# A change to a kernel

A Trainium2 kernel in Tile. Each change is traced through the code before it is run; then its result is given, and at the end why.

## The inputs

From the reference program:

~~~python
kernel_name = 'mk_conv_preact_d2_conv_nchw512_769f76'
~~~

The reference program's inputs, by name, type and shape:

~~~text
x: float32 [2, 512, 64, 64]
L0_conv_dw_w: float32 [512, 1, 3, 3]
L0_conv_dw_b: float32 [512]
L0_conv_ln_g: float32 [512]
L0_conv_ln_b: float32 [512]
L0_conv_off_w: float32 [512, 288]
L0_conv_off_b: float32 [288]
L0_conv_mask_w: float32 [512, 144]
L0_conv_mask_b: float32 [144]
L0_conv_in_w: float32 [512, 512]
L0_conv_in_b: float32 [512]
L0_conv_out_w: float32 [512, 512]
L0_conv_out_b: float32 [512]
L1_conv_Wq: float32 [64, 512]
L1_conv_Wk: float32 [64, 512]
L1_conv_Wv: float32 [512, 512]
L1_conv_align_w: float32 [64]
L1_conv_Wfc: float32 [512, 512]
L1_conv_bfc: float32 [512]
L1_conv_gamma: float32 [512]
L1_conv_beta: float32 [512]
~~~

## The kernel

This version passes the check below. Parts that the changes do not touch are left out, as marked.

~~~python
from collections import deque
from contextlib import ExitStack
import concourse.bass as bass
import concourse.tile as tile
from concourse import mybir
from concourse.masks import make_identity
from concourse._compat import with_exitstack
F32 = mybir.dt.float32
I32 = mybir.dt.int32
AF = mybir.ActivationFunctionType
ALU = mybir.AluOpType
AX = mybir.AxisListType
PSUM = bass.MemoryType.PSUM
DRAM = bass.MemoryType.DRAM
P = 128
NB = 2
C = 512
KB = C // P
H = W = 64
S = H * W
WP = W + 2
NPOS = WP * WP
XPL = 4420
G = 16
CG = C // G
NP = 9
GP = G * NP
CH = 512
NCH = S // CH
ROWS = CH // W
NT = S // P
NQ = NPOS // P
QLAST = NQ * P
CORNERS = (0, 1, WP, WP + 1)
DQ = 64
RND = 12582912.0
EPS = 1e-5
@with_exitstack
def general_path(ctx: ExitStack, tc: tile.TileContext, t_in: dict, out: bass.AP):
# ... lines 40 to 42 left out
    const = ctx.enter_context(tc.tile_pool(name="const", bufs=1))
    dram = ctx.enter_context(tc.tile_pool(name="dram", bufs=1, space=DRAM))
    tables = [dram.tile([NPOS * G, 4 * CG], F32, name=f"table{n}") for n in range(NB)]
    x1_d = [dram.tile([NCH, P, KB, CH], F32, name=f"x1_{n}") for n in range(NB)]
    c0_d = dram.tile([NCH, P, KB, CH], F32, name="c0")
    def load(name, shape, src=None, pool=const):
        t = pool.tile(shape, F32, name=f"{name}_sb")
        nc.sync.dma_start(t, t_in[name] if src is None else src)
        return t
    def load_w(name, cols, pool):
        return load(name, [P, KB, cols], t_in[name].rearrange("(kb p) m -> p kb m", p=P), pool)
    gmat = load("gmat", [P, P])
    ident = const.tile([P, P], F32, name="ident")
    make_identity(nc, ident)
    eps = const.tile([P, 1], F32, name="eps")
    nc.vector.memset(eps, EPS)
    stats2 = [const.tile([P, KB, NCH, 6], F32, name=f"stats2_{n}") for n in range(NB)]
    def group_norm(mv, k, small, psum):
        p1 = psum.tile([P, CH], F32, tag="st", name="gn_p1")
        nc.tensor.matmul(p1[:, : 2 * k], gmat, mv.rearrange("p k s -> p (k s)"), start=True, stop=True)
        gm = small.tile([P, k, 2], F32, name=f"gn_gm{k}")
        nc.vector.tensor_copy(gm.rearrange("p k s -> p (k s)"), p1[:, : 2 * k])
        d = small.tile([P, k], F32, name=f"gn_d{k}")
        nc.vector.tensor_sub(d, mv[:, :, 0], gm[:, :, 0])
        nc.vector.tensor_mul(d, d, d)
        p2 = psum.tile([P, CH], F32, tag="st", name="gn_p2")
        nc.tensor.matmul(p2[:, :k], gmat, d, start=True, stop=True)
        var = small.tile([P, k], F32, name=f"gn_var{k}")
        nc.vector.tensor_add(var, gm[:, :, 1], p2[:, :k])
        nc.scalar.activation(var, var, AF.Sqrt, bias=eps)
        sc = small.tile([P, k], F32, name=f"gn_sc{k}")
        nc.vector.reciprocal(sc, var)
        bi = small.tile([P, k], F32, name=f"gn_bi{k}")
        nc.vector.scalar_tensor_tensor(bi, gm[:, :, 0], -1.0, sc, ALU.mult, ALU.mult)
        return sc, bi
    with ExitStack() as l0:
        wp = l0.enter_context(tc.tile_pool(name="l0w", bufs=1))
        big = l0.enter_context(tc.tile_pool(name="l0big", bufs=4))
        cv = l0.enter_context(tc.tile_pool(name="l0conv", bufs=2))
        gp = l0.enter_context(tc.tile_pool(name="l0gather", bufs=4))
        sm = l0.enter_context(tc.tile_pool(name="l0small", bufs=2))
        ps = l0.enter_context(tc.tile_pool(name="l0ps", bufs=2, space=PSUM))
        xp = wp.tile([P, KB, XPL], F32, name="xp")
        for kb in range(KB):
# ... lines 87 to 90 left out
        in_w = load_w("L0_conv_in_w", C, wp)
# ... lines 92 to 104 left out
        ones = wp.tile([P, P], F32, name="ones_c")
        nc.vector.memset(ones, 1.0 / C)
        def build_table(n):
            for kb in range(KB):
                raw = []
                st = sm.tile([P, 8, 6], F32, name="gn_st")
                for h in range(2):
                    t = big.tile([P, S // 2], F32, tag="big", name="xraw")
# ... lines 113 to 116 left out
                mv = sm.tile([P, 1, 2], F32, name="gn_mv")
# ... lines 118 to 128 left out
            if QLAST < NPOS:
                z = sm.tile([(NPOS - QLAST) * G, 4 * CG], F32, name="zeros")
                nc.vector.memset(z, 0.0)
                nc.sync.dma_start(rows[QLAST * G :, :], z)
            for k in range(NQ):
                quad = big.tile([P, G, 4, CG], F32, tag="big", name="quad")
                for j, d in enumerate(CORNERS):
                    pq = ps.tile([P, C], F32, tag="mm", bufs=4, name="pq")
# ... lines 137 to 152 left out
        def features(n, ch):
            a = cv.tile([P, KB, CH], F32, tag="conv", name="conv")
# ... lines 155 to 166 left out
            def mean_over_c(src):
                p = ps.tile([P, CH], F32, tag="st", name="p_mean")
                for kb in range(KB):
                    nc.tensor.matmul(p, ones, src[:, kb, :], start=(kb == 0), stop=(kb == KB - 1))
                return p
            mu = mean_over_c(a)
            nc.vector.tensor_sub(a, a, mu.unsqueeze(1).to_broadcast([P, KB, CH]))
            f = cv.tile([P, KB, CH], F32, tag="feat", name="feat")
# ... lines 175 to 177 left out
            rstd = sm.tile([P, CH], F32, name="rstd", bufs=1)
# ... lines 179 to 190 left out
        def sampling(n, t):
            f = feats[n, t // 4]
            cols = slice((t % 4) * P, (t % 4 + 1) * P)
            po = ps.tile([P, C], F32, tag="mm", bufs=4, name="po")
# ... lines 195 to 198 left out
            xy = sm.tile([P, 2 * GP], F32, name="xy")
# ... lines 200 to 203 left out
            m = sm.tile([P, G, NP], F32, name="m")
# ... lines 205 to 207 left out
            r = sm.tile([P, 2 * GP], F32, name="r")
# ... lines 209 to 211 left out
            pos = sm.tile([P, GP], F32, name="pos", bufs=1)
            nc.vector.scalar_tensor_tensor(pos, r[:, GP:], float(WP), r[:, :GP], ALU.mult, ALU.add)
            idx = sm.tile([P, GP], I32, name="idx")
            nc.vector.scalar_tensor_tensor(idx, pos, float(G), gidx, ALU.mult, ALU.add)
            yield
            sx = sm.tile([P, G], F32, name="sx")
# ... lines 218 to 224 left out
            wt = sm.tile([P, GP, 4], F32, name="wt")
            lo = sm.tile([P, GP], F32, name="lo", bufs=1)
            hi = sm.tile([P, GP], F32, name="hi", bufs=1)
# ... lines 228 to 235 left out
        urgent, lazy = deque(), deque()
        def step(queue):
            while queue:
                try:
                    next(queue[0])
                    return
                except StopIteration:
                    queue.popleft()
        def drain(queue):
            while queue:
                step(queue)
# ... lines 247 to 250 left out
        for n in range(NB):
            for t in range(NT):
                ch, sub = divmod(t, 4)
                if sub == 0:
                    res = big.tile([P, KB, CH], F32, tag="big", name="res")
                    nc.sync.dma_start(res, x_v[n, :, :, ch * CH : (ch + 1) * CH])
                    dT = big.tile([P, KB, CH], F32, tag="big", name="dT")
# ... lines 258 to 265 left out
                acc = sm.tile([P, G, CG], F32, name="acc")
                for g in range(G):
                    v = gp.tile([P, NP, 4 * CG], F32, name="v")
# ... lines 269 to 282 left out
                pt = ps.tile([P, KB, P], F32, tag="tr", name="p_tr")
# ... lines 284 to 286 left out
                if sub == 3:
                    for cb in range(KB):
                        py = ps.tile([P, C], F32, tag="mm", bufs=4, name="py")
# ... lines 290 to 304 left out
    with ExitStack() as l1:
        xc = l1.enter_context(tc.tile_pool(name="xc", bufs=10))
        bnp = l1.enter_context(tc.tile_pool(name="bnp", bufs=1))
        gamma = load("L1_conv_gamma", [P, KB], None, bnp)
        beta = load("L1_conv_beta", [P, KB], None, bnp)
        bst = bnp.tile([P, KB, NB * NCH, 6], F32, name="bst")
        last = []
        with ExitStack() as at:
            aw = at.enter_context(tc.tile_pool(name="l1w", bufs=1))
            kv = at.enter_context(tc.tile_pool(name="l1kv", bufs=1))
            wk2 = at.enter_context(tc.tile_pool(name="l1work", bufs=2))
            ps = at.enter_context(tc.tile_pool(name="l1ps", bufs=2, space=PSUM))
# ... lines 317 to 321 left out
            ones = aw.tile([P, P], F32, name="ones_k")
            nc.vector.memset(ones, 1.0)
            nmz = aw.tile([P, 4, DQ + 1], F32, name="nmz")
            nc.vector.memset(nmz, 0.0)
            wv = xc.tile([P, KB, C], F32, tag="xc", name="wv")
            nc.sync.dma_start(wv, t_in["L1_conv_Wv"].rearrange("(kb p) m -> p kb m", p=P))
            wc = aw.tile([P, KB, C], F32, name="wc")
            for cb in range(KB):
                pw = ps.tile([P, C], F32, tag="mm", name="pw")
# ... lines 331 to 336 left out
            for n in range(NB):
                mv = wk2.tile([P, KB, 2], F32, name="mv2")
# ... lines 339 to 341 left out
                kT = kv.tile([DQ + 1, S], F32, name="kT")
                nc.vector.memset(kT[DQ : DQ + 1, :], 1.0)
                vt = kv.tile([P, S // P, C], F32, name="vt")
                xs = []
                for ch in range(NCH):
                    xt = xc.tile([P, KB, CH], F32, tag="xc", name="xt")
# ... lines 348 to 354 left out
                    pk = ps.tile([P, CH], F32, tag="mm", name="pk")
# ... lines 356 to 360 left out
                    for sub in range(4):
                        pv = ps.tile([P, C], F32, tag="av", bufs=4, name="pv")
# ... lines 363 to 368 left out
                def queries(qb):
                    pq = ps.tile([P, CH], F32, tag="mm", name="pq")
# ... lines 371 to 374 left out
                    q = wk2.tile([DQ + 1, CH], F32, name="q")
                    nc.scalar.activation(q[:DQ, :], pq[:DQ, :], AF.Tanh)
                    nc.vector.tensor_scalar(q[:DQ, :], q[:DQ, :], al, None, ALU.mult)
                    mx = wk2.tile([P, 4, NCH], F32, name="mx")
                    for qi in range(4):
                        for j in range(NCH):
                            pm = ps.tile([P, CH], F32, tag="mm", name="pm")
# ... lines 382 to 387 left out
                    pn = ps.tile([P, CH], F32, tag="mm", name="pn")
# ... lines 389 to 393 left out
                for qb in range(NCH):
                    qn = queries(qb + 1) if qb + 1 < NCH else None
                    av = [ps.tile([P, CH], F32, tag="av", bufs=4, name=f"av{cb}") for cb in range(KB)]
                    tot = wk2.tile([P, CH], F32, name="tot", bufs=1)
                    def probs(kt):
                        pS = ps.tile([P, CH], F32, tag="st", name="pS")
                        nc.tensor.matmul(pS, kT[:, kt * P : (kt + 1) * P], q, start=True, stop=True)
                        e = wk2.tile([P, CH], F32, name="e", bufs=3)
                        nc.scalar.activation(e, pS, AF.Exp)
                        if kt == 0:
                            nc.vector.tensor_copy(tot, e)
                        else:
                            nc.vector.tensor_add(tot, tot, e)
                        return e
# ... lines 408 to 416 left out
                    pr = ps.tile([P, CH], F32, tag="mm", name="pr")
                    nc.tensor.matmul(pr, ones, tot, start=True, stop=True)
                    rin = wk2.tile([P, CH], F32, name="rin", bufs=1)
                    nc.vector.reciprocal(rin, pr)
                    ct = xc.tile([P, KB, CH], F32, tag="xc", name="ct")
                    for cb in range(KB):
                        nc.vector.tensor_mul(ct[:, cb, :], av[cb], rin)
                        pf = ps.tile([P, CH], F32, tag="mm", name="pf")
# ... lines 425 to 438 left out
        fin = l1.enter_context(tc.tile_pool(name="fin", bufs=4))
        bmv = bnp.tile([P, KB, 2], F32, name="bmv")
        for kb in range(KB):
            nc.vector.bn_aggr(bmv[:, kb, :], bst[:, kb, :, :].rearrange("p a b -> p (a b)"))
        bsc = bnp.tile([P, KB], F32, name="bsc")
# ... lines 444 to 446 left out
        bsh = bnp.tile([P, KB], F32, name="bsh")
        nc.vector.tensor_mul(bsh, bmv[:, :, 0], bsc)
        nc.vector.tensor_sub(bsh, beta, bsh)
        for n in reversed(range(NB)):
            for ch in range(NCH):
                xr = fin.tile([P, KB, CH], F32, name="xr")
                nc.sync.dma_start(xr, x1_d[n][ch])
                if n + 1 < NB:
                    ct = fin.tile([P, KB, CH], F32, name="cr")
# ... lines 456 to 465 left out
WIN = W + 4
PR, PC = 4, 8
SY, SX = PR + 4, PC + 4
SN = SY * SX
PX = W // PC
SEL0 = (PR - 1) * SX + PC - 1
NW = 25
NSEQ = NB * NCH
SUM_MAX = 1e20
SCORE_MAX = 40.0
@with_exitstack
def kernel_body(ctx: ExitStack, tc: tile.TileContext, t_in: dict, out: bass.AP):
    nc = tc.nc
    keep = ctx.enter_context(tc.tile_pool(name="keep", bufs=1))
    far = keep.tile([P, NSEQ], F32, name="far")
    sums = keep.tile([P, 2, 4 * G], F32, name="sums")
    nc.vector.memset(sums, 0.0)
    al = keep.tile([DQ, 2], F32, name="al_f")
# ... lines 484 to 487 left out
    with tc.tile_pool(name="flag", bufs=1) as fp, tc.tile_pool(name="flagps", bufs=1, space=PSUM) as fps:
        ident = fp.tile([P, P], F32, name="ident_f")
        make_identity(nc, ident)
        om1 = fp.tile([P, 1], F32, name="om1")
        nc.vector.tensor_reduce(om1, far, AX.X, ALU.max)
        nc.vector.tensor_scalar(om1, om1, 0.0, 2.0, ALU.is_gt, ALU.mult)
        sm1 = fp.tile([P, 1], F32, name="sm1")
# ... lines 495 to 497 left out
        pt = fps.tile([1, P], F32, name="pt_f")
        nc.tensor.transpose(pt, om1, ident)
        om2 = fp.tile([1, 1], F32, name="om2")
        nc.vector.tensor_reduce(om2, pt, AX.X, ALU.max)
        pa = fps.tile([1, 1], F32, name="pa_f")
        nc.tensor.matmul(pa, al[:, 1:2], al[:, 0:1], start=True, stop=True)
        nc.vector.tensor_max(om2, om2, pa)
        beyond = keep.tile([1, 1], I32, name="beyond")
# ... lines 506 to 511 left out
def window_path(ctx: ExitStack, tc: tile.TileContext, t_in: dict, out: bass.AP, far: bass.AP, sums: bass.AP):
# ... lines 513 to 515 left out
    const = ctx.enter_context(tc.tile_pool(name="wconst", bufs=1))
    dram = ctx.enter_context(tc.tile_pool(name="wdram", bufs=1, space=DRAM))
    x1_d = [dram.tile([NCH, P, KB, CH], F32, name=f"wx1_{n}") for n in range(NB)]
    c0_d = dram.tile([NCH, P, KB, CH], F32, name="wc0")
    wc_d = dram.tile([P, KB, C], F32, name="wvfc")
    v_d = [[dram.tile([P, 7, C // 2], F32, name=f"wv{n}_{k}") for k in range(S // P // 2)] for n in range(NB)]
    def load(name, shape, src=None, pool=const, **kw):
        t = pool.tile(shape, F32, name=f"{name}_sb", **kw)
        nc.sync.dma_start(t, t_in[name] if src is None else src)
        return t
    def load_w(name, cols, pool, **kw):
        return load(name, [P, KB, cols], t_in[name].rearrange("(kb p) m -> p kb m", p=P), pool, **kw)
    gmat = load("gmat", [P, P])
    ident = const.tile([P, P], F32, name="ident")
    make_identity(nc, ident)
    eps = const.tile([P, 1], F32, name="eps")
    nc.vector.memset(eps, EPS)
    stats2 = [const.tile([P, KB, NCH, 6], F32, name=f"stats2_{n}") for n in range(NB)]
    def group_norm_steps(mv, k, small, psum, result):
        p1 = psum.tile([P, CH], F32, tag="mm", name="gn_p1")
        nc.tensor.matmul(p1[:, : 2 * k], gmat, mv.rearrange("p k s -> p (k s)"), start=True, stop=True)
        yield
        gm = small.tile([P, k, 2], F32, name=f"gn_gm{k}")
        nc.vector.tensor_copy(gm.rearrange("p k s -> p (k s)"), p1[:, : 2 * k])
        d = small.tile([P, k], F32, name=f"gn_d{k}")
        nc.vector.tensor_sub(d, mv[:, :, 0], gm[:, :, 0])
        nc.vector.tensor_mul(d, d, d)
        yield
        p2 = psum.tile([P, CH], F32, tag="mm", name="gn_p2")
        nc.tensor.matmul(p2[:, :k], gmat, d, start=True, stop=True)
        yield
        var = small.tile([P, k], F32, name=f"gn_var{k}")
        nc.vector.tensor_add(var, gm[:, :, 1], p2[:, :k])
        nc.scalar.activation(var, var, AF.Sqrt, bias=eps)
        yield
        sc = small.tile([P, k], F32, name=f"gn_sc{k}")
        nc.vector.reciprocal(sc, var)
        bi = small.tile([P, k], F32, name=f"gn_bi{k}")
        nc.vector.scalar_tensor_tensor(bi, gm[:, :, 0], -1.0, sc, ALU.mult, ALU.mult)
        result += [sc, bi]
    def group_norm(mv, k, small, psum):
        result = []
        for _ in group_norm_steps(mv, k, small, psum, result):
            pass
        return result
    with ExitStack() as l0:
        wp = l0.enter_context(tc.tile_pool(name="w0w", bufs=1))
        io = l0.enter_context(tc.tile_pool(name="w0io", bufs=1))
        cv = l0.enter_context(tc.tile_pool(name="w0conv", bufs=1))
        sm = l0.enter_context(tc.tile_pool(name="w0small", bufs=1))
        ps = l0.enter_context(tc.tile_pool(name="w0ps", bufs=4, space=PSUM))
        xt_d = [dram.tile([WIN, WIN, C], F32, name=f"xt_{n}") for n in range(NB)]
        xn = wp.tile([P, KB, ROWS + 2, W], F32, name="xn")
        bt = wp.tile([P, G, 2 * PX, PR * PC], F32, name="bt")
        awT = wp.tile([P, G, P], F32, name="awT")
        img = [bt.rearrange("p g q d -> p (g q d)")[:, h * S : (h + 1) * S] for h in range(2)]
        img += [
            io.tile([P, PX, C], F32, tag="patch", name=f"img{h}", bufs=2).rearrange("p q c -> p (q c)") for h in range(2)
        ]
        for kb in range(KB):
            for h in range(2):
                eng = nc.sync if h else nc.scalar
                eng.dma_start(img[kb][:, h * (S // 2) : (h + 1) * (S // 2)], x_v[0, :, kb, h * (S // 2) : (h + 1) * (S // 2)])
        in_w = load_w("L0_conv_in_w", C, wp)
        in_b = load("L0_conv_in_b", [P, KB], t_in["L0_conv_in_b"].rearrange("(kb p) -> p kb", p=P), wp)
        dw_w = load("L0_conv_dw_w", [P, KB, 9], None, wp)
        dw_b = load("L0_conv_dw_b", [P, KB], None, wp)
        ln_g = load("L0_conv_ln_g", [P, KB], None, wp)
        ln_b = load("L0_conv_ln_b", [P, KB], None, wp)
        om_w = wp.tile([P, KB, 3, NP, G], F32, name="om_w_pg")
        om_b = wp.tile([P, 3, NP, G], F32, name="om_b_pg")
        om_w0 = cv.tile([P, KB, 3 * GP], F32, tag="feat", name="om_w_sb")
        nc.sync.dma_start(om_w0, t_in["om_w"].rearrange("(kb p) m -> p kb m", p=P))
        om_b0 = cv.tile([P, 3 * GP], F32, tag="dT", name="om_b_sb", bufs=2)
        nc.sync.dma_start(om_b0, t_in["om_b"].partition_broadcast(P))
        for kb in range(KB):
# ... lines 592 to 595 left out
        ones = wp.tile([P, P], F32, name="ones_c")
        nc.vector.memset(ones, 1.0 / C)
        id32 = wp.tile([P, 32], F32, name="id32")
# ... lines 599 to 601 left out
        sel = wp.tile([P, SEL0 + SN], F32, name="sel")
# ... lines 603 to 607 left out
        edge = io.tile([P, C], F32, tag="res", name="edge", bufs=4)
# ... lines 609 to 615 left out
        def image_stats(n):
            mv = sm.tile([P, KB, 2], F32, name="gn_mv")
            size = CH if n == 0 else CH // 2
            pieces, ahead = deque((kb, h) for kb in range(KB) for h in range(S // size)), deque()
            for kb in range(KB):
                st = sm.tile([P, 16, 6], F32, name="gn_st")
                for h in range(S // size):
                    if n == 0:
                        t = img[kb][:, h * size : (h + 1) * size]
                    else:
                        while len(ahead) < 3 and pieces:
                            k2, h2 = pieces.popleft()
                            ahead.append(io.tile([P, size], F32, name="xraw", bufs=3))
# ... lines 629 to 637 left out
            gn[n] = [sm.tile([P, KB], F32, name=f"gn_{k}{n}") for k in ("scale", "bias")]
            nc.vector.tensor_copy(gn[n][0], sc)
            nc.vector.tensor_copy(gn[n][1], bi)
        def project(i):
# ... lines 642 to 646 left out
            def read(kb):
                if i == 0:
                    raws.append(img[kb][:, lo * W : hi * W].rearrange("p (r c) -> p r c", c=W))
                else:
                    t = io.tile([P, ROWS + 2, W], F32, name="raw", bufs=3)
                    nc.sync.dma_start(t[:, : hi - lo, :].rearrange("p r c -> p (r c)"), x_v[n, :, kb, lo * W : hi * W])
                    raws.append(t[:, : hi - lo, :])
# ... lines 654 to 668 left out
            for t in range(ROWS // 2):
                pq = ps.tile([P, C], F32, tag="mm", name="pq")
# ... lines 671 to 676 left out
                xj = io.tile([P, C], F32, name="xj", bufs=2)
# ... lines 678 to 682 left out
        def features(i):
            a = cv.tile([P, KB, CH], F32, tag="conv", name="conv")
            def tap_of(kb, tap):
                dy, dx = tap // 3, tap % 3 - 1
                acc = a[:, kb, :].rearrange("p (r c) -> p r c", c=W)
                src = xn[:, kb, dy : dy + ROWS, max(dx, 0) : W + min(dx, 0)]
                return acc[:, :, max(-dx, 0) : W + min(-dx, 0)], src, dw_w[:, kb, tap : tap + 1]
# ... lines 690 to 693 left out
            for kb in range(KB):
# ... lines 695 to 699 left out
                if kb == 1:
                    tot = sm.tile([P, CH], F32, tag="tot", name="tot")
# ... lines 702 to 705 left out
            def mean_over_c(tot):
                p = ps.tile([P, CH], F32, tag="mm", name="p_mean")
                nc.tensor.matmul(p, ones, tot, start=True, stop=True)
                return p
# ... lines 710 to 712 left out
            f = cv.tile([P, KB, CH], F32, tag="feat", name="feat")
            for kb in range(KB):
                nc.scalar.activation(f[:, kb, :], a[:, kb, :], AF.Square)
                if kb == 1:
                    sq = sm.tile([P, CH], F32, tag="tot", name="sq")
# ... lines 718 to 722 left out
            rstd = sm.tile([P, CH], F32, tag="tot", name="rstd")
# ... lines 724 to 736 left out
        def weights(i):
            f = feats.pop(i)
            o = sm.tile([P, 3, NP, 4 * G], F32, name="o")
            aw = sm.tile([P, 5, 5, 4 * G], F32, name="aw")
            nc.gpsimd.memset(aw.rearrange("p y x q -> p (y x q)"), 0.0)
            for t in range(4):
                po = ps.tile([P, CH], F32, tag="mm", name="po")
# ... lines 744 to 757 left out
            tx = sm.tile([P, 2, 3, NP, 4 * G], F32, tag="tx", name="tx")
# ... lines 759 to 767 left out
            sx = sm.tile([P, 4 * G], F32, name="sx")
            nc.vector.tensor_reduce(sx, m.rearrange("p k q -> p q k"), AX.X, ALU.add)
            rs = sm.tile([P, 4 * G], F32, name="rs")
# ... lines 771 to 775 left out
            my = sm.tile([P, 3, NP, 4 * G], F32, name="my")
# ... lines 777 to 780 left out
            for k in (4, 0, 1, 2, 3, 5, 6, 7, 8):
                kx, ky = divmod(k, 3)
                dst = aw[:, ky : ky + 3, kx : kx + 3, :]
                pk = dst if k == 4 else sm.tile([P, 3, 3, 4 * G], F32, tag="pk", name="pk")
# ... lines 785 to 791 left out
            at = sm.tile([P, G, 4, 32], F32, tag="tx", name="at")
# ... lines 793 to 796 left out
            for b in range(4):
                pt = ps.tile([P, 4, P], F32, tag="mm", name="p_tr")
# ... lines 799 to 803 left out
        def fetch(i, s):
            if i >= NSEQ:
                return
            n, ch = divmod(i, NCH)
            t = io.tile([P, PX, C], F32, name="patch", bufs=2)
            for p in range(PX):
                nc.sync.dma_start(
                    t[:SN, p, :], xt_d[n][ch * ROWS + PR * s : ch * ROWS + PR * s + SY, PC * p : PC * p + SX, :]
                )
            patches[i, s] = t
        def sample(i):
            n, ch = divmod(i, NCH)
            at = [awT[32 * t : 32 * t + NW].rearrange("w g (c s r p) -> w c r g s p", c=2, s=2, r=PR) for t in range(4)]
            for d0 in range(0, PR * PC, 4):
                pb = ps.tile([P, 4, 2 * PX * G], F32, tag="big", bufs=2, name="pb")
# ... lines 819 to 828 left out
            def read(cb):
                res[cb] = io.tile([P, CH], F32, name="res", bufs=4)
                nc.sync.dma_start(res[cb], x_v[n, :, cb, ch * CH : (ch + 1) * CH])
            dT = cv.tile([P, KB, CH], F32, tag="dT", name="dT", bufs=2)
            for s in range(2):
                xp = patches.pop((i, s))
                for cb in range(KB):
                    pa = ps.tile([P, PX, 4, PR * PC], F32, tag="big", bufs=2, name="pa")
# ... lines 837 to 853 left out
            for cb in range(KB):
                py = ps.tile([P, CH], F32, tag="mm", name="py")
# ... lines 856 to 865 left out
        def run(*generators):
            for gen in generators:
                for _ in gen:
                    pass
        class Chain:
            def __init__(self, stage, i):
                self.steps = stage(i) if 0 <= i < NSEQ else iter(())
            def __call__(self, steps=1):
                for _ in range(steps):
                    next(self.steps, None)
            def rest(self):
                for _ in self.steps:
                    pass
        def period(y, v, m, w, f, g, p, more):
            p()
            y()
            v(4)
            f(4)
            y()
            for taps in (9, 7, 6, 6):
                m(2)
                w()
                more()
                f(taps)
                w()
                more()
            w()
            m()
            w()
            m()
            f()
            y()
            f()
            m()
            p()
            w(2)
            y(2)
            w()
            m()
            p()
            f()
            w(2)
            p()
            y(2)
            f()
            y()
            m()
            p()
            more()
            for k, steps in enumerate((1, 2, 2, 2)):
                p()
                w(steps)
                if k == 0:
                    f()
                p()
                more()
                if k < 3:
                    m()
                if k == 0:
                    f()
                if k == 2:
                    g()
            w()
        def value_weights():
            wv, wf = [cv.tile([P, KB, C], F32, tag="dT", name=name, bufs=2) for name in ("wv", "wf")]
            nc.sync.dma_start(wv, t_in["L1_conv_Wv"].rearrange("(kb p) m -> p kb m", p=P))
            nc.sync.dma_start(wf, t_in["wfcT"].rearrange("(kb p) m -> p kb m", p=P))
            for cb in range(KB):
                pw = ps.tile([P, C], F32, tag="mm", name="pw")
                for kb in range(KB):
                    nc.tensor.matmul(
                        pw, wv[:, kb, cb * P : (cb + 1) * P], wf[:, kb, :], start=(kb == 0), stop=(kb == KB - 1)
                    )
                t = io.tile([P, C], F32, tag="res", name="wc_part", bufs=4)
                nc.scalar.copy(t, pw)
                nc.sync.dma_start(wc_d[:, cb, :], t)
                yield
        def output_bias():
            pb = ps.tile([P, C], F32, tag="mm", name="p_bias")
            for cb in range(KB):
                for kb in range(KB):
                    nc.tensor.matmul(
                        pb[:, cb : cb + 1], out_w[:, kb, cb * P : (cb + 1) * P], in_b[:, kb : kb + 1],
                        start=(kb == 0), stop=(kb == KB - 1),
                    )
            nc.vector.tensor_add(out_b, out_b, pb[:, :KB])
            yield
# ... lines 953 to 957 left out
        fetch(0, 1)
        later, y, f = image_stats(1), Chain(sample, NSEQ), Chain(features, 2)
        with tc.manual_schedule():
            f()
            for i in range(NSEQ):
                if i == NCH - 3:
                    run(later)
                w, m, g = Chain(weights, i + 1), Chain(sample, i), Chain(features, i + 3)
                period(y, v, m, w, f, g, Chain(project, i + 3), lambda: next(later, None))
                y, v, f = m, w, g
            y.rest()
    with ExitStack() as l1, tc.manual_schedule():
        cp = l1.enter_context(tc.tile_pool(name="w1c", bufs=NCH))
        bnp = l1.enter_context(tc.tile_pool(name="w1bnp", bufs=1))
        bst = bnp.tile([P, KB, NB * NCH, 6], F32, name="bst")
        last, res = [], []
        HC = C // 2
        HQ = CH // 2
        NPAIR = S // P // 2
        with ExitStack() as at, ExitStack() as inner:
            aw = at.enter_context(tc.tile_pool(name="w1w", bufs=1))
            wk = at.enter_context(tc.tile_pool(name="w1work", bufs=2))
            iw = inner.enter_context(tc.tile_pool(name="w1in", bufs=1, side="right"))
            vw = inner.enter_context(tc.tile_pool(name="w1v", bufs=3, side="right"))
            vv = inner.enter_context(tc.tile_pool(name="w1vv", bufs=3, side="right"))
            ps = at.enter_context(tc.tile_pool(name="w1ps", bufs=1, space=PSUM))
            def bank(i, name):
                return ps.tile([P, CH], F32, tag=f"A{i}", name=name)
            class Bank:
                def tile(self, shape, dtype, tag, name):
                    return ps.tile(shape, dtype, tag="A1", name=name)
            wkq = iw.tile([P, 2, KB, 2, DQ], F32, name="wkq")
            al = iw.tile([P, 1], F32, name="al2")
            for h in range(2):
                nc.sync.dma_start(wkq[:, h, :, h, :], t_in["wkT"].rearrange("(kb p) m -> p kb m", p=P))
                nc.sync.dma_start(wkq[:, h, :, 1 - h, :], t_in["wqT"].rearrange("(kb p) m -> p kb m", p=P))
                nc.sync.dma_start(al[h * DQ : (h + 1) * DQ, :], t_in["L1_conv_align_w"])
            ones = iw.tile([P, P], F32, name="ones_k")
            nc.vector.memset(ones, 1.0)
            def chunk(n, ch):
                t = cp.tile([P, KB, CH], F32, tag="c", name="xt")
                (nc.scalar if n else nc.sync).dma_start(t, x1_d[n][ch])
                return t
            def load_pixels(n, i):
                pair = [chunk(n, 2 * i + h) for h in range(2)]
                return pair, [cp.tile([P, 2, 2, CH], F32, tag="c", name=name) for name in ("xsa", "xsb")]
            def sum_pixels(engine, pair, sums):
                (a1, a2), (sa, sb) = [x.rearrange("p (j r) q -> p j r q", j=2) for x in pair], sums
                engine.tensor_add(sa[:, 0], a2[:, 0], a2[:, 1])
                engine.tensor_sub(sa[:, 1], sa[:, 0], a1[:, 0])
                engine.tensor_sub(sb[:, 0], a1[:, 0], a2[:, 0])
                engine.tensor_sub(sb[:, 1], a1[:, 1], sa[:, 1])
            def value_output():
                t = wk.tile([P, KB, C], F32, tag="x", name="wc", bufs=1)
                nc.sync.dma_start(t, wc_d)
                return t
            def sum_value_output(wc):
                t = wk.tile([P, 2, 4, HC], F32, tag="tx", name="wcs", bufs=1)
                b = wc.rearrange("p (j r) (l c) -> p j r l c", j=2, l=2)
                nc.vector.tensor_sub(t[:, :, 0, :], b[:, 0, :, 1, :], b[:, 0, :, 0, :])
                nc.vector.tensor_sub(t[:, :, 1, :], b[:, 1, :, 1, :], t[:, :, 0, :])
                nc.vector.tensor_sub(t[:, :, 2, :], b[:, 1, :, 1, :], b[:, 0, :, 1, :])
                nc.vector.tensor_sub(t[:, :, 3, :], t[:, :, 1, :], b[:, 1, :, 0, :])
                return t
            def normalize(t, sc, bi):
                for kb in range(KB):
                    nc.scalar.activation(
                        t[:, kb, :], t[:, kb, :], AF.Identity, bias=bi[:, kb : kb + 1], scale=sc[:, kb : kb + 1]
                    )
            pixels = {0: load_pixels(0, 0)}
            wc = value_output()
            pixels[1] = load_pixels(0, 1)
            mv = bnp.tile([P, NB * KB, 2], F32, name="mv2")
            for k in range(NB * KB):
                nc.vector.bn_aggr(mv[:, k, :], stats2[k // KB][:, k % KB, :, :].rearrange("p a b -> p (a b)"))
            both = group_norm(mv, NB * KB, bnp, Bank())
            norms = [[t[:, n * KB : (n + 1) * KB] for t in both] for n in range(NB)]
            w7 = aw.tile([P, 2, 7, HC], F32, name="w7")
            bfc = load("L1_conv_bfc", [P, KB], None, aw)
            gamma = load("L1_conv_gamma", [P, KB], None, bnp)
            beta = load("L1_conv_beta", [P, KB], None, bnp)
            for x in pixels[0][0]:
                normalize(x, *norms[0])
            sum_pixels(nc.vector, *pixels[0])
            wcs = sum_value_output(wc)
            kq = iw.tile([P, NCH, CH], F32, name="kq")
            qs, tots, made, vs, v7s = {}, {}, {}, {}, {}
            def queries(qb):
                rows = slice(DQ * (1 - qb % 2), DQ * (2 - qb % 2))
                nc.vector.tensor_scalar(kq[rows, qb, :], kq[rows, qb, :], al[rows], None, ALU.mult)
                q = vw.tile([P, CH], F32, name="q", bufs=2)
                for h in range(2):
                    nc.vector.tensor_copy(q[h * DQ : (h + 1) * DQ, :], kq[rows, qb, :])
                qs[qb] = q
            def produce(qb, kp):
                pS = ps.tile([P, 2, CH], F32, tag="st", name="pS")
# ... lines 1054 to 1058 left out
                e = vw.tile([P, 4, HQ], F32, name="e")
                nc.scalar.activation(e.rearrange("p a q -> p (a q)"), pS.rearrange("p h q -> p (h q)"), AF.Exp)
                tt = vw.tile([P, 3, HQ], F32, name="tt")
                t3 = wk.tile([P, HQ], F32, name="t3", bufs=NPAIR + 2)
# ... lines 1063 to 1067 left out
                if kp == 0:
                    tots[qb] = vw.tile([P, CH], F32, name="tot", bufs=2)
# ... lines 1070 to 1074 left out
            def operands(b, tt):
                return (b(0), b(2), tt[:, 0, :], tt[:, 1, :], b(3), tt[:, 2, :])
            def values(n, i, t):
                cols = slice(t * P, (t + 1) * P)
                (x1, x2), (sa, sb) = pixels[i]
                products = (
                    (x1[:, 0:2], wc[:, 0:2, :HC]), (x1[:, 2:4], wc[:, 2:4, :HC]), (sa[:, 1], wcs[:, :, 1, :]),
                    (sa[:, 0], wcs[:, :, 0, :]), (sb[:, 1], wc[:, 2:4, HC:]), (sb[:, 0], wcs[:, :, 2, :]),
                    (x2[:, 2:4], wcs[:, :, 3, :]),
                )
                p = []
                for j, (a, b) in enumerate(products):
                    if j % 2 == 0:
                        pv = bank((4 * t + j // 2) % 6, "pv")
                    p.append(pv[:, (j % 2) * HC : (j % 2 + 1) * HC])
                    for r in range(2):
                        nc.tensor.matmul(p[j], a[:, r, cols], b[:, r, :], start=(r == 0), stop=(r == 1))
                v = vv.tile([P, 7, HC], F32, name="v")
                u = vw.tile([P, 4, HQ], F32, tag="e", name="u")
                nc.scalar.copy(u[:, 0, :], p[0])
                nc.vector.tensor_add(v[:, 0, :], u[:, 0, :], p[1])
                nc.vector.tensor_add(u[:, 1, :], u[:, 0, :], p[2])
                nc.vector.tensor_add(u[:, 2, :], u[:, 1, :], p[3])
                nc.vector.tensor_add(u[:, 3, :], u[:, 2, :], p[4])
                nc.vector.tensor_add(v[:, 5, :], u[:, 2, :], p[5])
                nc.vector.tensor_add(u[:, 1, :], u[:, 1, :], p[5])
                nc.vector.tensor_sub(v[:, 1, :], u[:, 1, :], p[6])
                nc.vector.tensor_add(v[:, 3, :], u[:, 3, :], v[:, 5, :])
                nc.vector.tensor_sub(v[:, 2, :], v[:, 3, :], v[:, 0, :])
                nc.vector.tensor_sub(v[:, 6, :], v[:, 0, :], u[:, 3, :])
                nc.vector.tensor_sub(v[:, 4, :], v[:, 1, :], v[:, 2, :])
                nc.sync.dma_start(v_d[n][4 * i + t], v)
            def output_weights(wf):
                nc.scalar.copy(w7[:, :, 0, :], wf[0][:, :, 0, :])
                nc.scalar.copy(w7[:, :, 1, :], wf[1][:, :, 0, :])
                nc.scalar.copy(w7[:, :, 5, :], wf[1][:, :, 1, :])
                nc.vector.tensor_sub(w7[:, :, 6, :], wf[0][:, :, 0, :], wf[0][:, :, 1, :])
                nc.vector.tensor_add(w7[:, :, 3, :], wf[0][:, :, 1, :], wf[1][:, :, 1, :])
                nc.vector.tensor_sub(w7[:, :, 2, :], w7[:, :, 3, :], w7[:, :, 0, :])
                nc.vector.tensor_sub(w7[:, :, 4, :], w7[:, :, 1, :], w7[:, :, 2, :])
            def load_values(n, kp, queue=nc.sync):
                v = vv.tile([P, 7, HC], F32, name="v")
                queue.dma_start(v[:, :6, :], v_d[n][kp][:, :6, :])
                return v
            def load_seventh(n, kp):
                v = wk.tile([P, HC], F32, name="v7", bufs=13)
                nc.sync.dma_start(v, v_d[n][kp][:, 6, :])
                return v
            for n in range(NB):
# ... lines 1124 to 1126 left out
                for j in range(2 if n == 0 else 0):
                    wf.append(vv.tile([P, 7, HC], F32, name="v")[:, :4, :].rearrange("p (r i) c -> p r i c", r=2))
# ... lines 1129 to 1132 left out
                for i in range(NCH // 2):
# ... lines 1134 to 1136 left out
                    pk = ps.tile([P, 2, CH], F32, tag="st", name="pk")
# ... lines 1138 to 1147 left out
                    for t in range(4):
                        values(n, i, t)
                        if wf and i == 0 and t == 0:
                            output_weights(wf)
                        if t in (0, 1) and i + 1 < NCH // 2:
                            normalize(pixels[i + 1][0][t], sc, bi)
                            if t:
                                sum_pixels(nc.gpsimd, *pixels[i + 1])
                        if i + 1 == NCH // 2 and t in (1, 2):
                            produce(0, t - 1)
                ready = [load_values(n, kp, nc.scalar) for kp in range(2)]
                rest = iter(())
                for qb in range(NCH):
                    acc = {}
                    for kp in range(NPAIR + 2):
                        if kp + 2 < NPAIR:
                            produce(qb, kp + 2)
                        if kp == NPAIR - 1:
                            pr = ps.tile([P, 2, CH], F32, tag="st", name="pr")[:, 0, :]
# ... lines 1167 to 1169 left out
                            tx = wk.tile([P, 2, 4, HQ], F32, tag="tx", name="tx", bufs=1)
# ... lines 1171 to 1174 left out
                            rin = wk.tile([P, CH], F32, name="rin", bufs=1)
# ... lines 1176 to 1179 left out
                        if kp == 2:
                            xq = wk.tile([P, KB, CH], F32, tag="x", name="xq", bufs=1)
# ... lines 1182 to 1207 left out
                    ct = cp.tile([P, KB, CH], F32, tag="c", name="ct")
                    u = wk.tile([P, 2, 2, HQ], F32, tag="u", name="u", bufs=1)
# ... lines 1210 to 1216 left out
                    if n + 1 == NB and qb + 1 == NCH:
                        inner.close()
                        rp = l1.enter_context(tc.tile_pool(name="w1res", bufs=NCH, side="right", reuse_waits="tile"))
                        for ch in range(NCH):
                            res.append(rp.tile([P, KB, CH], F32, tag="xr", name="xr"))
# ... lines 1222 to 1252 left out
                    def finish_chunk(qb=qb, ct=ct, p7=p7, rin=rin):
                        t = wk.tile([P, 2, 2, HQ], F32, tag="u", name="t7", bufs=1)
# ... lines 1255 to 1277 left out
        fin = l1.enter_context(tc.tile_pool(name="w1fin", bufs=3, reuse_waits="tile"))
        def fetch(ch):
            tiles = []
            for k, src in enumerate((c0_d, x1_d[0])):
                pool, tag = (fin, f"r{k}") if ch < 3 else ((cp, "c"), (rp, "xr"))[k]
                tiles.append(pool.tile([P, KB, CH], F32, tag=tag, name=f"r{k}"))
                nc.sync.dma_start(tiles[k], src[ch])
            return tiles
        ready = [fetch(ch) for ch in range(3)]
        bmv = bnp.tile([P, KB, 2], F32, name="bmv")
        for kb in range(KB):
            nc.vector.bn_aggr(bmv[:, kb, :], bst[:, kb, :, :].rearrange("p a b -> p (a b)"))
        bsc = bnp.tile([P, KB], F32, name="bsc")
# ... lines 1291 to 1293 left out
        bsh = bnp.tile([P, KB], F32, name="bsh")
# ... lines 1295 to 1332 left out
def kernel(**inputs):
# ... lines 1334 to 1337 left out
    for name, a in _arrays(inputs).items():
        arrays[f"in_{name}"] = a
        aps[name] = nc.dram_tensor(f"in_{name}", a.shape, mybir.dt.from_np(a.dtype), kind="ExternalInput").ap()
    out = nc.dram_tensor("out_0", (NB, C, H, W), F32, kind="ExternalOutput").ap()
# ... lines 1342 to 1346 left out
~~~

## The check

Each version is built for the chip and then run in the instruction-level simulator with its race detector on. The run must end, and the outputs must be finite and agree with the reference within bounds. A version can fail by a data race, a semaphore race, a deadlock, NaN or inf, wrong values, a read of memory that it has not written, or a refusal by the build. The simulator fills memory that was never written with NaN and refuses most reads of bytes that still belong to an earlier tile. Tile gives a tile its slot at its first write; tiles of one tag take their slots in the order in which the code first writes them, while other ready work may be reordered; a deadlock over slots is found when the kernel is built.

## Change 1, to the kernel above

~~~diff
--- before.py
+++ after.py
@@ -531,6 +531,7 @@
     eps = const.tile([P, 1], F32, name="eps")
     nc.vector.memset(eps, EPS)
     stats2 = [const.tile([P, KB, NCH, 6], F32, name=f"stats2_{n}") for n in range(NB)]
+    norm0 = []
     def group_norm_steps(mv, k, small, psum, result):
         p1 = psum.tile([P, CH], F32, tag="mm", name="gn_p1")
         nc.tensor.matmul(p1[:, : 2 * k], gmat, mv.rearrange("p k s -> p (k s)"), start=True, stop=True)
@@ -566,6 +567,7 @@
         ps = l0.enter_context(tc.tile_pool(name="w0ps", bufs=4, space=PSUM))
         xt_d = [dram.tile([WIN, WIN, C], F32, name=f"xt_{n}") for n in range(NB)]
         xn = wp.tile([P, KB, ROWS + 2, W], F32, name="xn")
+        in_w = wp.tile([P, KB, C], F32, name="in_w")
         bt = wp.tile([P, G, 2 * PX, PR * PC], F32, name="bt")
         awT = wp.tile([P, G, P], F32, name="awT")
         img = [bt.rearrange("p g q d -> p (g q d)")[:, h * S : (h + 1) * S] for h in range(2)]
@@ -576,7 +578,7 @@
             for h in range(2):
                 eng = nc.sync if h else nc.scalar
                 eng.dma_start(img[kb][:, h * (S // 2) : (h + 1) * (S // 2)], x_v[0, :, kb, h * (S // 2) : (h + 1) * (S // 2)])
-        in_w = load_w("L0_conv_in_w", C, wp)
+        nc.sync.dma_start(in_w, t_in["L0_conv_in_w"].rearrange("(kb p) m -> p kb m", p=P))
         in_b = load("L0_conv_in_b", [P, KB], t_in["L0_conv_in_b"].rearrange("(kb p) -> p kb", p=P), wp)
         dw_w = load("L0_conv_dw_w", [P, KB, 9], None, wp)
         dw_b = load("L0_conv_dw_b", [P, KB], None, wp)
@@ -926,6 +928,41 @@
                 if k == 2:
                     g()
             w()
+        def next_to_last(y, v, m, w):
+            y()
+            w(8)
+            v(4)
+            y(2)
+            for steps in (1, 1, 2, 1):
+                m(2)
+                w(steps)
+            m()
+            for k in range(4):
+                w(2)
+                m()
+                y((2, 2, 1, 0)[k])
+            w(2)
+            m(2)
+            y.rest()
+        def image_norm(n):
+            mv = const.tile([P, KB, 2], F32, name=f"mv2_{n}")
+            for k in range(KB):
+                nc.vector.bn_aggr(mv[:, k, :], stats2[n][:, k, :, :].rearrange("p a b -> p (a b)"))
+            yield
+            yield from group_norm_steps(mv, KB, const, ps, norm0)
+        def last_period(y, v, m, _):
+            norm = image_norm(0)
+            y()
+            v(4)
+            for steps in (2, 2, 2, 1):
+                m(2)
+                y(steps)
+                next(norm, None)
+            for _ in range(8):
+                m()
+                next(norm, None)
+            for _ in norm:
+                pass
         def value_weights():
             wv, wf = [cv.tile([P, KB, C], F32, tag="dT", name=name, bufs=2) for name in ("wv", "wf")]
             nc.sync.dma_start(wv, t_in["L1_conv_Wv"].rearrange("(kb p) m -> p kb m", p=P))
@@ -963,11 +1000,15 @@
                 if i == NCH - 3:
                     run(later)
                 w, m, g = Chain(weights, i + 1), Chain(sample, i), Chain(features, i + 3)
+                if i + 2 >= NSEQ:
+                    (next_to_last if i + 1 < NSEQ else last_period)(y, v, m, w)
+                    y, v = m, w
+                    continue
                 period(y, v, m, w, f, g, Chain(project, i + 3), lambda: next(later, None))
                 y, v, f = m, w, g
             y.rest()
     with ExitStack() as l1, tc.manual_schedule():
-        cp = l1.enter_context(tc.tile_pool(name="w1c", bufs=NCH))
+        cp = l1.enter_context(tc.tile_pool(name="w1c", bufs=NCH, reuse_waits="tile"))
         bnp = l1.enter_context(tc.tile_pool(name="w1bnp", bufs=1))
         bst = bnp.tile([P, KB, NB * NCH, 6], F32, name="bst")
         last, res = [], []
@@ -977,7 +1018,7 @@
         with ExitStack() as at, ExitStack() as inner:
             aw = at.enter_context(tc.tile_pool(name="w1w", bufs=1))
             wk = at.enter_context(tc.tile_pool(name="w1work", bufs=2))
-            iw = inner.enter_context(tc.tile_pool(name="w1in", bufs=1, side="right"))
+            iw = inner.enter_context(tc.tile_pool(name="w1in", bufs=1, side="right", reuse_waits="tile"))
             vw = inner.enter_context(tc.tile_pool(name="w1v", bufs=3, side="right"))
             vv = inner.enter_context(tc.tile_pool(name="w1vv", bufs=3, side="right"))
             ps = at.enter_context(tc.tile_pool(name="w1ps", bufs=1, space=PSUM))
@@ -985,21 +1026,23 @@
                 return ps.tile([P, CH], F32, tag=f"A{i}", name=name)
             class Bank:
                 def tile(self, shape, dtype, tag, name):
-                    return ps.tile(shape, dtype, tag="A1", name=name)
+                    return ps.tile(shape, dtype, tag="A5", name=name)
             wkq = iw.tile([P, 2, KB, 2, DQ], F32, name="wkq")
             al = iw.tile([P, 1], F32, name="al2")
-            for h in range(2):
-                nc.sync.dma_start(wkq[:, h, :, h, :], t_in["wkT"].rearrange("(kb p) m -> p kb m", p=P))
-                nc.sync.dma_start(wkq[:, h, :, 1 - h, :], t_in["wqT"].rearrange("(kb p) m -> p kb m", p=P))
-                nc.sync.dma_start(al[h * DQ : (h + 1) * DQ, :], t_in["L1_conv_align_w"])
+            pixels = {}
+            def first_loads():
+                for h in range(2):
+                    nc.scalar.dma_start(wkq[:, h, :, h, :], t_in["wkT"].rearrange("(kb p) m -> p kb m", p=P))
+                    nc.scalar.dma_start(wkq[:, h, :, 1 - h, :], t_in["wqT"].rearrange("(kb p) m -> p kb m", p=P))
+                    nc.scalar.dma_start(al[h * DQ : (h + 1) * DQ, :], t_in["L1_conv_align_w"])
             ones = iw.tile([P, P], F32, name="ones_k")
             nc.vector.memset(ones, 1.0)
-            def chunk(n, ch):
+            def chunk(n, ch, queue):
                 t = cp.tile([P, KB, CH], F32, tag="c", name="xt")
-                (nc.scalar if n else nc.sync).dma_start(t, x1_d[n][ch])
+                queue.dma_start(t, x1_d[n][ch])
                 return t
             def load_pixels(n, i):
-                pair = [chunk(n, 2 * i + h) for h in range(2)]
+                pair = [chunk(n, 2 * i + h, nc.scalar if n or i == 0 else nc.sync) for h in range(2)]
                 return pair, [cp.tile([P, 2, 2, CH], F32, tag="c", name=name) for name in ("xsa", "xsb")]
             def sum_pixels(engine, pair, sums):
                 (a1, a2), (sa, sb) = [x.rearrange("p (j r) q -> p j r q", j=2) for x in pair], sums
@@ -1024,14 +1067,18 @@
                     nc.scalar.activation(
                         t[:, kb, :], t[:, kb, :], AF.Identity, bias=bi[:, kb : kb + 1], scale=sc[:, kb : kb + 1]
                     )
-            pixels = {0: load_pixels(0, 0)}
+            pixels[0] = load_pixels(0, 0)
+            first_loads()
             wc = value_output()
             pixels[1] = load_pixels(0, 1)
-            mv = bnp.tile([P, NB * KB, 2], F32, name="mv2")
-            for k in range(NB * KB):
-                nc.vector.bn_aggr(mv[:, k, :], stats2[k // KB][:, k % KB, :, :].rearrange("p a b -> p (a b)"))
-            both = group_norm(mv, NB * KB, bnp, Bank())
-            norms = [[t[:, n * KB : (n + 1) * KB] for t in both] for n in range(NB)]
+            def second_norm():
+                mv = bnp.tile([P, KB, 2], F32, name="mv2")
+                for k in range(KB):
+                    nc.vector.bn_aggr(mv[:, k, :], stats2[1][:, k, :, :].rearrange("p a b -> p (a b)"))
+                yield
+                yield from group_norm_steps(mv, KB, bnp, Bank(), norms[1])
+            norms = [norm0, []]
+            later = second_norm()
             w7 = aw.tile([P, 2, 7, HC], F32, name="w7")
             bfc = load("L1_conv_bfc", [P, KB], None, aw)
             gamma = load("L1_conv_gamma", [P, KB], None, bnp)
@@ -1149,6 +1196,9 @@
                         values(n, i, t)
                         if wf and i == 0 and t == 0:
                             output_weights(wf)
+                        if n == 0 and i == 0 and t:
+                            for _ in range(2 if t < 3 else 4):
+                                next(later, None)
                         if t in (0, 1) and i + 1 < NCH // 2:
                             normalize(pixels[i + 1][0][t], sc, bi)
                             if t:
~~~

### Trace

1. The hunks in order.
 - `norm0 = []`: a Python list in `window_path`.
 - `in_w` becomes `wp.tile([P, KB, C])` ahead of `bt`; its load stays on `nc.sync`.
 - `next_to_last`, `image_norm`, `last_period`: new step orders for i = 14 and 15, with norm tiles in `const` and PSUM tag "mm" of `w0ps`.
 - The loop dispatches to them when `i + 2 >= NSEQ`.
 - `cp` and `iw` take `reuse_waits="tile"`.
 - `Bank.tile` moves from tag "A1" to "A5".
 - `first_loads` puts the wkq and al loads on `nc.scalar`, after `pixels[0]`.
 - `chunk` takes a queue.
 - The joint norm over NB * KB is split into `norm0` and the generator `second_norm`.
 - `next(later, None)` is interleaved after `values(0, 0, t)` for t = 1, 2, 3.

2. `in_w`. It has shape [P, 4, 512] F32, the same bytes as the tile that `load_w` made, only allocated earlier in `wp`. `nc.sync.dma_start(in_w, ...)` fills all of it before the projections run. No pool total changes. Closed.

3. Does `norm0` hold `[sc, bi]` before use? `last_period` runs at i = 15 and ends with `for _ in norm: pass`, so `result += [sc, bi]` executes. The tiles lie in `const`, which outlives l0. The inputs `stats2[0]` belong to image 0, chunks 0 to 7, whose samples ended many periods earlier. `normalize(x, *norms[0])` then unpacks two tiles. Closed.

4. Do the "mm" banks in `last_period` hold up? `w0ps` has 4 of them. The second `next(norm)` writes gn_p1, and the third copies it out. Between them come m(2) and y(2). The printed part of `sample` uses "big" for pb and pa, and "mm" for py only, so at most about two py tiles come between. Parts of `sample` are left out, but nothing printed exhausts four banks.

5. Are step counts preserved? In `period`, w gets 8 + 2 + 2 + 1 + 2 + 7 + 1 = 23; in `next_to_last`, 8 + 5 + 8 + 2 = 23. y gets 8 in both, followed by `y.rest()` in the new one. m gets 16 in `period`; in `next_to_last`, 8 + 1 + 4 + 2 = 15. `last_period` then gives `sample(14)` 1 + 2 + 2 + 2 + 1 = 8, without a rest, and `y, v = m, w` drops that chain. That totals 23 steps against the former 24. Whether the 24th step does work depends on yields in the left-out lines of `sample`, so this stays an open question and carries no verdict.

6. The first loads. `load_pixels(0, 0)` reads `x1_d[0]` on the scalar queue, then `first_loads` writes the two halves of wkq and al. Both fills precede the use in the i loop. `wkq[:, h, :, h, :]` and `wkq[:, h, :, 1 - h, :]` together cover all four (h, half) blocks. The operands are DRAM to SBUF, and the Trainium skill's DMA page allows the ACT queue as HWDGE. `reuse_waits="tile"` is an option that `rp` and `fin` already carry; its inner working is not printed.

7. Does `second_norm` finish? It yields once after bn_aggr, and `group_norm_steps` yields four times (after p1, after d, after p2, after var). Six `next` calls finish it. The loop gives 2 at t = 1, 2 at t = 2 and 4 at t = 3, which is 8. `norms[1]` is therefore filled during n = 0, i = 0, before image 1. The count is sufficient.

8. Where does its PSUM tile sit between calls? `Bank.tile` gives tag "A5" in `w1ps`, `bufs=1`: one slot. `values` takes `bank((4 * t + j // 2) % 6, "pv")` at j = 0, 2, 4, 6:
 - t = 0: A0, A1, A2, A3.
 - t = 1: A4, A5, A0, A1.
 - t = 2: A2, A3, A4, A5.
 - t = 3: A0, A1, A2, A3.
So A5 is used by t = 1 (products 2 and 3) and by t = 2 (product 6).

9. The interleave by hand, at n = 0, i = 0.
 - t = 1: `values(0, 0, 1)` writes A5 and reads it with the adds of p[2] and p[3].
 - After it, next 1 emits the four bn_aggr. Next 2 emits the gn_p1 matmul into A5, which waits for those adds; they stand earlier, so it can go. It stops at the first `yield`. The only reader of gn_p1, `nc.vector.tensor_copy(gm..., p1[:, : 2 * k])`, is not yet emitted.
 - t = 2: `values(0, 0, 2)` is an ordinary function and emits everything at once. At j = 6 its pv asks for A5. The slot is still gn_p1's, to be released after the gm copy.
 - Its vector ops follow, among them `nc.vector.tensor_sub(v[:, 1, :], u[:, 1, :], p[6])`, which reads that pv.
 - Only after that does next 3 emit the gm copy, on VectorE too.

10. Is that a cycle? The p[6] matmul on TensorE waits for A5 to be released by the gm copy. The gm copy stands on the vector queue behind the subtraction that reads p[6]. The subtraction waits for the p[6] matmul. The Trainium skill's TensorE page states that VectorE is strict FIFO, so the copy cannot overtake.

11. Could a reordering break the cycle? Tiles of one tag are first written in code order, so pv cannot take A5 before gn_p1. The gm copy could in principle be moved ahead of the subtraction, since its own inputs are ready. But this part lies under `with ExitStack() as l1, tc.manual_schedule():`, where the written order is the schedule. With the order kept, the cycle closes on every run. A second slot would avoid it, but `w1ps` has `bufs=1` and `Bank.tile` passes no `bufs`.

12. Did the previous form have this hazard? There `group_norm` ran all steps in one go before any `values`, so each A1 tile was read before the next request for the tag. Splitting it over t is what leaves gn_p1 open across `values`.

13. The remaining interleave. Next 3 and 4 at t = 2 emit gm, d and the gn_p2 matmul, leaving gn_p2 open over t = 3. That trip uses A0 to A3 only, so gn_p2 alone would be harmless; its reader comes in the four calls after t = 3. The fault is only at gn_p1 over t = 2.

14. Weighing. The A5 cycle at n = 0, i = 0, t = 2 follows from printed lines and is a slot deadlock, which is found while the kernel is built and hence before any value is computed. The possible lost step of `sample(14)` is uncertain and would appear only in a run. The forecast is a deadlock over the A5 slot; the remaining doubt is whether the scheduler may still move the gm copy forward.

Verdict before the run: it deadlocks (chance of passing: 7 in 100).

### Result

The version deadlocked.

~~~text
DeadlockException: Deadlock detected!
Tile pv_7402 (needed by I-7403, InstMatmult from kernel.py::1138) is waiting for a slot of tag 'A5' of pool 'w1ps' (bufs=1); all of that tag's slots are held by gn_p1_7377.
If the tiles on a line above must be live at the same time, raise bufs= for their tag or give some of them another tag.
  line 1392, in kernel: with tile.TileContext(nc) as tc:
~~~

## Trying a fix

Steps 8 to 11 found this fault: the message's `pv_7402`, waiting for tag 'A5' of 'w1ps' (bufs=1), is product 6 of `values(0, 0, 2)`, and `gn_p1_7377` is the open norm tile. The repair must emit the `gm` copy before that call, yet keep the norm interleaved.

~~~diff
--- before.py
+++ after.py
@@ -1198,5 +1198,5 @@
                             output_weights(wf)
                         if n == 0 and i == 0 and t:
-                            for _ in range(2 if t < 3 else 4):
+                            for _ in range(3 if t == 1 else 1 if t == 2 else 4):
                                 next(later, None)
                         if t in (0, 1) and i + 1 < NCH // 2:
~~~

Three calls after t = 1 emit `bn_aggr`, the gn_p1 matmul and its copy, so A5 can be released before t = 2 asks for it. The single call after t = 2 opens gn_p2, while t = 3 takes only A0 to A3. Four calls then finish the generator, and no pool grows. The main doubt is the possible missing step of `sample(14)` from step 5, which the build failure could have hidden; the new `reuse_waits` options weigh less. Chance of passing: 66 in 100.

The patched version read memory that it had not written, or went out of bounds.

~~~text
RuntimeError: Attempt to read data for sbuf tensor stats2_1_116 (id: 13) accessed memory that's partially uninitialized
~~~

### A second try, on top of the first

The first patch removed the slot deadlock; the build now ends and a second fault shows. The message names `stats2_1_116` as partially uninitialized. `second_norm` reads every chunk of `stats2[1]`, and chunk 6 belongs to i = 14. The step counts were 16 + 8 = 24 for `sample(14)`; now `next_to_last` gives 15 and `last_period` 8, 23 in all. Then `y, v = m, w` drops the chain, and the final `y.rest()` drains only `sample(15)`. The lost step likely writes the last statistics of chunk 6, though those lines are left out. The repair must finish `sample(14)`. Draining `y` after the four-pass loop of `last_period` does so before the eight further `m()` calls, so its tiles are not held open across them.

~~~diff
--- before.py
+++ after.py
@@ -959,4 +959,5 @@
                 y(steps)
                 next(norm, None)
+            y.rest()
             for _ in range(8):
                 m()
~~~

`y.rest()` runs whatever remains of `sample(14)`, so the statistics of chunk 6 should be complete before `second_norm` reads them. The new risk is that gn_p2 is open in tag "mm" while the remainder runs; with four slots and probably one lost step, that should fit. A race brought by `reuse_waits="tile"`, or a further fault hidden until now, remains possible but less likely. Chance of passing: 80 in 100.

The patched version passed the check.

The run confirms both patches together, in the simulator and not on a chip; the first did not pass the check alone, and the second was not run alone. They cure the slot cycle and the lost statistics. Three calls instead of two come before t = 2, and the rest of `sample(14)`, which change 1 dropped, runs before the last eight `m()` calls. That this rest writes chunk 6's statistics leans on left-out lines, as the second try says with "likely". Taking m(3) at the end of `next_to_last` would restore the former 24 calls.

## Why change 1 failed

The deciding rule is the check's: a one-slot tag is handed on only when its tile's last use is done, and where the written order is the schedule, a generator must not yield between such a tile's write and its read if the code run meanwhile asks for the tag and the read then stands, on its engine, behind an instruction that waits for the tile asked for. The joint `group_norm` had protected the tag by running to its end before any `values`.

The second fault has its own rule: every part of a tile must be written before instructions such as `bn_aggr` read the tile whole. Dropping a `Chain` does not run its remaining steps. Before the change, `sample(14)` got 16 calls as `m` and 8 as `y`, which covered it.

On a chip. The build stops while the instructions are being ordered, so no program exists and nothing reaches a chip.

The trace in hindsight. Steps 8 to 10 hold and decided the first result. The message confirms the holder and the waiter, and agrees with step 11 that the copy was not moved ahead; the second slot that step 11 names would not fit, since tags A0 to A5 take six banks and "st" two, all eight. Step 13 was borne out: `gn_p2` stood open over t = 3 in the patched version, which passed. Step 5's open count, 23 against 24, proved to be a real fault that the stopped build had hidden.

To carry over. When a norm is cut into generator steps interleaved with code that cycles through the same one-slot PSUM tags, run each trip by hand and check that no tile is left written but unread when the next trip asks for its tag, with the read queued behind work that needs the new tile. When a step order is rewritten, count the calls that each chain gets before it is dropped.
